# A change to a kernel

A Trainium2 kernel in raw Bass. Each change is traced through the code before it is run; then its result is given, and at the end why.

## The inputs

The reference program's inputs, by name, type and shape:

~~~text
L0_attn_x: float32 [2, 4096, 512]
L0_attn_time_maa_x: float32 [512]
L0_attn_time_maa: float32 [4, 1, 1, 512]
L0_attn_maa_w1: float32 [128, 512]
L0_attn_maa_w2: float32 [4, 32, 512]
L0_attn_decay_w1: float32 [64, 512]
L0_attn_decay_w2: float32 [64, 512]
L0_attn_aaa_w1: float32 [16, 512]
L0_attn_aaa_w2: float32 [16, 512]
L0_attn_kkk_w1: float32 [16, 512]
L0_attn_kkk_w2: float32 [16, 512]
L0_attn_gate_w1: float32 [128, 512]
L0_attn_gate_w2: float32 [128, 512]
L0_attn_ma_w1: float32 [16, 512]
L0_attn_ma_w2: float32 [16, 512]
L0_attn_mk_w1: float32 [16, 512]
L0_attn_mk_w2: float32 [16, 512]
L0_attn_time_decay: float32 [512]
L0_attn_time_faaaa: float32 [512]
L0_attn_time_aaaaa: float32 [512]
L0_attn_time_misc_a: float32 [512]
L0_attn_time_misc_k: float32 [512]
L0_attn_Wr: float32 [512, 512]
L0_attn_Wk: float32 [512, 512]
L0_attn_Wv: float32 [512, 512]
L0_attn_Wo: float32 [512, 512]
L0_attn_ln_w: float32 [512]
L0_attn_ln_b: float32 [512]
L0_ffn_weight_q: int8 [512, 512]
L0_ffn_weight_scale: float32 [512]
L0_ffn_bias: float32 [512]
~~~

## The kernel

This version passes the check below. Parts that the changes do not touch are left out, as marked.

~~~python
from contextlib import ExitStack
import concourse.bass as bass
from concourse import mybir
F32 = mybir.dt.float32
BF16 = mybir.dt.bfloat16
I32 = mybir.dt.int32
ALU = mybir.AluOpType
ACT = mybir.ActivationFunctionType
AX = mybir.AxisListType
P = 128
HS = 32
CHUNK = 32
HALF = CHUNK // 2
TB = 64
DECAY_SCALE = -0.6065306597126334
LN_EPS = 1e-5
GN_EPS = 64e-5
KK_FLOOR = 1e-24
SIG_FLOOR = 2.0 ** -60
SS_SCALE = 2.0 ** 20
LN_SS_SCALE = 20 * 0.6931471805599453
Q_EPS = 1e-6
ROUND = 1.5 * 2.0 ** 23
ONE_WA, ONE_MA, ONE_MK = 80, 112, 48
def count(i, per_tile, k):
    return i * per_tile + k
def rwkv_ffn_kernel(nc, a, out):
    B, T, C = a["x"].shape
    KB = C // P
    QH = P // HS
    NC = TB // CHUNK
    G = KB * B * NC
    GS = KB * B
    TOK = B * TB
    W = KB * TOK
    NT = T // TB
    assert TOK == P and W == 512 and C % P == 0
    with ExitStack() as ctx:
        def sb(name, shape, dt=F32):
            return ctx.enter_context(nc.sbuf_tensor(name, shape, dt))
        def sem(name):
            return ctx.enter_context(nc.semaphore(name))
# ... lines 43 to 53 left out
        AAA, MA, KKK, MK = range(4)
# ... lines 55 to 64 left out
        mask_half = sb("mask_half", [P, CHUNK])
# ... lines 66 to 81 left out
        XWA, XK, XV, XRG = range(4)
# ... lines 83 to 102 left out
        def in_spare(groups):
            lo_, hi_ = spare_used[0], spare_used[0] + groups * HS
            assert hi_ <= KB * C * 2
            spare_used[0] = hi_
            return spare[:, lo_:hi_].rearrange("p (g t) -> p g t", t=HS)
        plast = sb("plast", [P, G, 2])
        vT2 = sb("vT2", [P, G, 2, HS])
        vT = sb("vT", [P, G, HS])
        vT_raw = in_spare(G)
        v_sum = sb("v_sum", [P, G])
        qk = in_spare(G)
        qkT = sb("qkT", [P, G, HS])
        rk = sb("rk", [P, G])
        km = sb("km", [P, G, 3, CHUNK])
        first = sb("first", [P, G, 4, CHUNK])
        pw = sb("pw", [P, G, 2, CHUNK])
        pt = in_spare(G)
        te = in_spare(G)
        bt2, kt2 = (in_spare(2 * G).rearrange("p (g h) t -> p g h t", h=2) for _ in range(2))
        tx = sb("tx", [P, G, CHUNK])
        rhs_sb = sb("rhs_sb", [P, GS, HS])
        u2 = sb("u2", [P, GS, 2, HS])
        state = [sb(f"state{n}", [P, GS, HS]) for n in range(2)]
        s_old2 = sb("s_old2", [P, GS, 2, HS])
        gate = sb("gate", [P, W])
        rkv = sb("rkv", [P, W])
        xres = sb("xres", [P, C])
        y_sb, yc, ysq = sb("y_sb", [P, W]), sb("yc", [P, W]), sb("ysq", [P, W])
        gn_var = sb("gn_var", [P, G])
        gn_rstd = sb("gn_rstd", [P, W])
        bn2, mv2, rs2 = sb("bn2", [P, 6]), sb("mv2", [P, 2]), sb("rs2", [P, 2])
        x2n = sb("x2n", [P, C])
        qs = sb("qs", [P, 3])
        q_bf = sb("q_bf", [P, C], BF16)
        qT = sb("qT", [P, KB, TOK], BF16)
        x2b = sb("x2b", [P, C])
        o_sb = sb("o_sb", [P, C])
        fb = [ctx.enter_context(nc.psum_tensor(f"bank{n}", [P, 512], F32)) for n in range(4)]
        bank_a, bank_b = (ctx.enter_context(nc.psum_tensor(f"bank_{n}", [P, 1024], F32)) for n in "ab")
        MIX_BANK = (1, 3, 2, 0)
        (x_loaded, res_loaded, stored, mix_loaded, project_loaded, loaded, zeroed, pool_const, const_done, masks_done,
         ffn_done) = (
            sem(n) for n in ("x_loaded", "res_loaded", "stored", "mix_loaded", "project_loaded", "loaded", "zeroed",
                             "pool_const", "const_done", "masks_done", "ffn_done"))
        (p_xT, p_lo, p_xm, p_hid, p_hg, p_z, p_gates, p_k, p_v, p_r) = (
            sem(f"p_{n}") for n in "xT lo xm hid hg z gates k v r".split())
        (v_st1, v_shift1, v_xx, v_mix, v_xm, v_w, v_cum, v_kk, v_sqT, v_kss, v_ss, v_rn, v_kkn, v_a, v_b,
         v_wm, v_k, v_q) = (
            sem(f"v_{n}") for n in
            "st1 shift1 xx mix xm w cum kk sqT kss ss rn kkn a b wm k q".split())
        (a_xn, a_carry, a_xT, a_lo, a_hid, a_hg, a_z, a_sig, a_a, a_ma, a_mk, a_k, a_sq, a_lnsig, a_p, a_pinv,
         a_lnss, a_rn, a_ew, a_v, a_r) = (
            sem(f"a_{n}") for n in
            "xn carry xT lo hid hg z sig a ma mk k sq lnsig p pinv lnss rn ew v r".split())
        g_rs1, g_xm, g_keep, g_kp, g_kz, g_kkp = (sem(f"g_{n}") for n in "rs1 xm keep kp kz kkp".split())
        (p_sb, p_sk, p_pw, p_t4, p_t, p_rhs, p_u, p_s, p_g) = (
            sem(f"p_{n}") for n in "sb sk pw t4 t rhs u s g".split())
        (v_pl, v_vraw, v_vsum, v_vT, v_qkT, v_rk, v_blT, v_klT, v_pm, v_km, v_e, v_ptT, v_sums, v_te, v_t4, v_tx,
         v_teT, v_t, v_rhs, v_state, v_rkv) = (
            sem(f"v_{n}") for n in
            "pl vraw vsum vT qkT rk blT klT pm km e ptT sums te t4 tx teT t rhs state rkv".split())
        a_pw, a_u, a_y, a_g, a_b2, a_k2, a_vT2 = (sem(f"a_{n}") for n in "pw u y g b2 k2 vT2".split())
        g_qk, g_qkf, g_rkv = (sem(f"g_{n}") for n in "qk qkf rkv".split())
        sold = sem("sold")
        p_o, p_qT, p_ffn = (sem(f"p_{n}") for n in "o qT ffn".split())
        (v_ysqT, v_yvar, v_yrs, v_z1, v_yg, v_x2, v_st2, v_x2n, v_qs, v_q1, v_q2, v_ffn) = (
            sem(f"v_{n}") for n in "ysqT yvar yrs z1 yg x2 st2 x2n qs q1 q2 ffn".split())
        a_ysq, a_lnv, a_rstd, a_affine, a_qT = (sem(f"a_{n}") for n in "ysq lnv rstd affine qT".split())
        g_z3, g_rs2, g_x2b, g_out = (sem(f"g_{n}") for n in "z3 rs2 x2b out".split())
        x_tiles = a["x"].rearrange("b (n t) c -> n b t c", t=TB)
        out_tiles = out.rearrange("b (n t) c -> n b t c", t=TB)
        def rows(name):
            return a[name].rearrange("(k p) n -> p k n", p=P)
        R1 = a["decay_w1"].shape[1]
        R2 = a["aaa_w1"].shape[1]
        RG = a["maa_w2"].shape[1]
        LIN = 64
        assert R1 <= LIN and R2 <= 16 and RG == HS
        mix_loads = [(maa_x[:], a["time_maa_x"]), (maa[:], a["time_maa"]), (w_maa1[:], rows("maa_w1"))] + [
            (w_maa2[RG * g:RG * (g + 1), :], a["maa_w2"][g]) for g in range(4)]
        mix_padded_loads = [
            (w_hwa[:, :, 0:R1], rows("decay_w1")),
            (w_hwa[:, :, LIN:LIN + R2], rows("aaa_w1")),
# ... lines 186 to 211 left out
        MIX_LOADED = 16 * (len(mix_loads) + len(mix_padded_loads))
        PROJECT_LOADED = 16 * len(project_loads)
        LOADED = 16 * len(other_loads)
        block = ctx.enter_context(nc.Block())
        def quad(h):
            return slice(HS * h, HS * h + HS)
        def two_heads(h):
            return slice(2 * HS * h, 2 * HS * h + 2 * HS)
        def pairs(bank):
            return bank[:].rearrange("p (g j t) -> p g j t", j=2, t=CHUNK)
        RHS, OUT, NEW, SOL = range(4)
        def step_bank(c):
            return (bank_b, bank_a)[c]
        def step_part(c, part):
            return step_bank(c)[:].rearrange("p (g j t) -> p g j t", j=4, t=CHUNK)[:, :, part, :]
        POWERS = 3
        @block.sync
        def _(sp):
            def load_x(i):
                sp.wait_ge(a_xn, count(i, 1, 0))
                for b in range(B):
                    sp.dma_start(xin[b * TB:(b + 1) * TB, :], x_tiles[i, b]).then_inc(x_loaded, 16)
            def load_residual(m):
                sp.wait_ge(stored, count(m, 32, 0))
                sp.wait_ge(g_x2b, count(m, 1, 0))
                sp.wait_ge(v_x2n, count(m, 1, 0))
                for b in range(B):
                    sp.dma_start(xres[b * TB:(b + 1) * TB, :], x_tiles[m, b]).then_inc(res_loaded, 16)
            def store(m):
                sp.wait_ge(g_out, count(m, 1, 1))
                for b in range(B):
                    sp.dma_start(out_tiles[m, b], o_sb[b * TB:(b + 1) * TB, :]).then_inc(stored, 16)
            for b in range(B):
                sp.dma_start(xin[b * TB:(b + 1) * TB, :], x_tiles[0, b]).then_inc(x_loaded, 16)
            for dst, src in mix_loads:
                sp.dma_start(dst, src).then_inc(mix_loaded, 16)
            sp.wait_ge(zeroed, 2)
            for dst, src in mix_padded_loads:
                sp.dma_start(dst, src).then_inc(mix_loaded, 16)
            sp.wait_ge(zeroed, 5)
            for dst, src in project_loads:
                sp.dma_start(dst, src).then_inc(project_loaded, 16)
            for dst, src in other_loads:
                sp.dma_start(dst, src).then_inc(loaded, 16)
            for b in range(B):
                sp.dma_start(xres[b * TB:(b + 1) * TB, :], x_tiles[0, b]).then_inc(res_loaded, 16)
            for j in range(1, 4):
                load_x(j)
# ... lines 260 to 263 left out
            for n in range(NT - 4, NT):
                store(n)
                if n < NT - 1:
                    load_residual(n + 1)
            sp.wait_ge(stored, 32 * NT)
        @block.gpsimd
        def _(pool):
            steps = [0]
            def then(ins):
                steps[0] += 1
                ins.then_inc(pool_const, 1)
                pool.wait_ge(pool_const, steps[0])
            def keep(t, base, per_row, per_col, compare=ALU.is_ge, fill=0.0):
                then(pool.affine_select(out=t, in_=t, compare_op=compare, fill=fill, base=base,
                                        pattern=[[per_col, t.shape[1]]], channel_multiplier=per_row))
            def constants():
# ... lines 280 to 301 left out
                then(pool.memset(chunk_reset[:].rearrange("p (g t) -> p g t", t=CHUNK)[:, :, 0:1], 0.0))
                pool.memset(state[0][:], 0.0).then_inc(v_state, 1)
                pool.memset(xT[:, :, :, 0:1], 0.0).then_inc(const_done, 1)
            def masks():
# ... lines 306 to 322 left out
                nc.gpsimd.tensor_tensor(first[:, :, 1, HALF:], ident_half[:].unsqueeze(1).to_broadcast([P, G, HALF]),
                                        ident_half[:].unsqueeze(1).to_broadcast([P, G, HALF]),
                                        ALU.mult).then_inc(pool_const, 1)
                nc.gpsimd.tensor_tensor(aq[:, :, 2, :], ident32[:].unsqueeze(1).to_broadcast([P, G, HS]),
                                        ident32[:].unsqueeze(1).to_broadcast([P, G, HS]),
                                        ALU.mult).then_inc(masks_done, 1)
            def by_chunk(t):
                return t[:].rearrange("p (g t) -> p g t", t=CHUNK)
            def mul(out_, in0, in1):
                return nc.gpsimd.tensor_tensor(out_, in0, in1, ALU.mult)
            def add(out_, in0, in1):
                return nc.gpsimd.tensor_tensor(out_, in0, in1, ALU.add)
            def norm_rstd(i):
                pool.wait_ge(v_st1, count(i, 3, 3))
                nc.gpsimd.tensor_tensor(rs1[:, 1:2], rs1[:, 0:1], minus_half[:], ALU.pow).then_inc(g_rs1, 1)
            def mixed_inputs(i, first, last):
                for n in range(first, last + 1):
                    pool.wait_ge(v_xm, count(i, 4, n + 1))
                    add(xm[n][:], xm[n][:], xT[:, :, :, 1:]).then_inc(g_xm, 1)
            def kept_keys(i):
                pool.wait_ge(v_k, count(i, 1, 0))
                pool.wait_ge(a_a, count(i, 1, 1))
                pool.wait_ge(a_ma, count(i, 1, 1))
                mul(kept[:], ga[:], gma[:]).then_inc(g_keep, 1)
            def undecayed(i):
                pool.wait_ge(a_pinv, count(i, 1, 1))
                mul(kmod[:], by_chunk(kraw), pinv[:, :, 1:]).then_inc(g_kp, 1)
                pool.wait_ge(v_kkn, count(i, 1, 1))
                mul(kkp[:], by_chunk(kk), pinv[:, :, 1:]).then_inc(g_kkp, 1)
                pool.wait_ge(g_kp, count(i, 1, 1))
                pool.wait_ge(a_ew, count(i, 1, 1))
                mul(kmod[:], kmod[:], by_chunk(z)).then_inc(g_kz, 1)
            def bonus(m):
                pool.wait_ge(v_q, count(m, 1, 1))
                mul(qk, aq[:, :, 1, :], kt[:]).then_inc(g_qk, 1)
            def weighted_bonus(m):
                pool.wait_ge(v_qkT, count(m, 1, 1))
                by_block = qkT[:].rearrange("p (k n) t -> p k n t", k=KB)
                mul(by_block, by_block, faaaa_T[:].unsqueeze(2).to_broadcast([P, KB, B * NC, HS])).then_inc(g_qkf, 1)
            def bonus_values(m):
                pool.wait_ge(v_rk, count(m, 1, 1))
                mul(qkT[:], vT_raw, rk[:].unsqueeze(2).to_broadcast([P, G, HS])).then_inc(g_rkv, 1)
            def decayed_state(m):
                pool.wait_ge(v_pl, count(m, 1, 1))
                pool.wait_ge(v_state, count(m, NC, 1))
                pl = plast[:].rearrange("p (g c) h -> p g c h", c=NC)[:, :, 0, :].unsqueeze(3).to_broadcast(
                    [P, GS, 2, HS])
                mul(s_old2[:], state[0][:].unsqueeze(2).to_broadcast([P, GS, 2, HS]), pl).then_inc(sold, 1)
            def add_bonus(n):
                pool.wait_ge(a_affine, count(n, 1, 1))
                add(yc[:], yc[:], rkv[:]).then_inc(g_z3, 1)
            def norm2_rstd(n):
                pool.wait_ge(v_st2, count(n, 3, 3))
                nc.gpsimd.tensor_tensor(rs2[:, 1:2], rs2[:, 0:1], minus_half[:], ALU.pow).then_inc(g_rs2, 1)
            def residual_bias(n):
                add(x2b[:], xres[:], ffn_bias[:]).then_inc(g_x2b, 1)
            def finish_rows(n):
                pool.wait_ge(g_x2b, count(n, 1, 1))
                pool.wait_ge(v_ffn, count(n, 1, 1))
                add(o_sb[:], o_sb[:], x2b[:]).then_inc(g_out, 1)
            def tile_step(i, mix=True, project=True, solve=True, finish=True):
                j, m, n = i + 1, i - 1, i - 2
                if mix:
                    norm_rstd(j)
                if project:
                    kept_keys(i)
                if solve:
                    decayed_state(m)
                    bonus(m)
                if finish:
                    add_bonus(n)
                if solve:
                    weighted_bonus(m)
                if project:
                    undecayed(i)
                if solve:
                    bonus_values(m)
                if finish:
                    norm2_rstd(n)
                    residual_bias(n)
                if mix:
                    mixed_inputs(j, XWA, XRG)
                if finish:
                    finish_rows(n)
            constants()
            tile_step(-1, project=False, solve=False, finish=False)
            masks()
            tile_step(0, solve=False, finish=False)
            pool.wait_ge(masks_done, 1)
            pool.wait_ge(loaded, LOADED)
            pool.wait_ge(ffn_done, 2)
            tile_step(1, finish=False)
# ... lines 415 to 420 left out
        def _(act):
            def run(out_, in_, func, **kw):
                return nc.scalar.activation(out_, in_, func, **kw)
            def normalised(i):
                act.wait_ge(v_shift1, count(i, 1, 1))
                act.wait_ge(p_xT, count(i, 1, 0))
                run(xn[:], xin[:], ACT.Identity, scale=rs1[:, 1:2], bias=shift1[:]).then_inc(a_xn, 1)
            def front_transposed(i):
                act.wait_ge(g_xm, count(i, 4, 0))
                act.wait_ge(v_mix, count(i, 1, 0))
                run(xT[:, :, :, 0:1], xT[:, :, :, TB:TB + 1], ACT.Copy).then_inc(a_carry, 1)
                act.wait_ge(a_carry, count(i, 1, 1))
                act.wait_ge(p_xT, count(i, 1, 1))
                run(xT[:, :, :, 1:], fb[3][:].rearrange("p (k b t) -> p k b t", k=KB, b=B),
                    ACT.Copy).then_inc(a_xT, 1)
            def low_rank(i):
                act.wait_ge(p_lo, count(i, 1, 1))
                run(lo[:], fb[3][:, 0:TOK], ACT.Tanh).then_inc(a_lo, 1)
            def hidden(i, n):
                act.wait_ge(p_hid, count(i, 2, n + 1))
                if n == 0:
                    run(hid[0][0:LIN, :], fb[3][0:LIN, 0:TOK], ACT.Tanh)
                    run(hid[0][LIN:, :], fb[3][LIN:, 0:TOK], ACT.Identity, bias=one_wa[LIN:, :]).then_inc(a_hid, 1)
                else:
                    run(hid[1][0:HS, :], fb[2][0:HS, 0:TOK], ACT.Tanh)
                    run(hid[1][HS:, :], fb[2][HS:LIN, 0:TOK], ACT.Identity, bias=one_k[HS:LIN, :]).then_inc(a_hid, 1)
            def gate_hidden(i):
                act.wait_ge(p_hg, count(i, 1, 1))
                run(hid[2][:], fb[1][:, 0:TOK], ACT.Tanh).then_inc(a_hg, 1)
            def keys(i):
                act.wait_ge(p_k, count(i, 1, 1))
                act.wait_ge(g_kp, count(i, 1, 0))
                run(kraw[:], fb[0][:], ACT.Copy, scale=-1.0).then_inc(a_k, 1)
            def decay_gate(i):
                act.wait_ge(p_z, count(i, 1, 1))
                run(z[:], fb[0][:], ACT.Copy).then_inc(a_z, 1)
                run(sig[:], fb[0][:], ACT.Sigmoid).then_inc(a_sig, 1)
            def squares(i):
                act.wait_ge(v_kk, count(i, 1, 1))
                act.wait_ge(v_sqT, count(i, 1, 0))
                run(sq[:], kk[:], ACT.Square).then_inc(a_sq, 1)
            def a_gate(i):
                act.wait_ge(p_gates, count(i, 1, 1))
                act.wait_ge(v_b, count(i, 1, 0))
                run(ga[:], fb[0][:], ACT.Sigmoid, scale=-1.0).then_inc(a_a, 1)
            def ma_gate(i):
                act.wait_ge(p_gates, count(i, 1, 1))
                run(gma[:], fb[2][:], ACT.Sigmoid, scale=-1.0).then_inc(a_ma, 1)
            def mk_gate(i):
                act.wait_ge(p_gates, count(i, 1, 1))
                run(gmk[:], fb[3][:], ACT.Sigmoid).then_inc(a_mk, 1)
            def log_sigmoid(i):
                act.wait_ge(a_sig, count(i, 1, 1))
                act.wait_ge(v_w, count(i, 1, 0))
                run(lnsig[:], sig[:], ACT.Ln, bias=sig_floor[:]).then_inc(a_lnsig, 1)
            def log_squares(i):
                act.wait_ge(v_ss, count(i, 1, 1))
                run(kss[:], kss[:], ACT.Ln, scale=SS_SCALE).then_inc(a_lnss, 1)
            def exponentials(i):
                act.wait_ge(a_lnss, count(i, 1, 1))
                run(kss[:], kss[:], ACT.Exp, scale=-0.5, bias=ss_shift[:]).then_inc(a_rn, 1)
                act.wait_ge(v_cum, count(i, 1, 1))
                cum_c = cum[:].rearrange("p (g t) -> p g t", t=CHUNK)
                act.wait_ge(v_pl, count(i, 1, 0))
                run(pinv[:, :, 0:CHUNK], cum_c, ACT.Exp, scale=DECAY_SCALE).then_inc(a_pinv, 1)
                run(pdec[:, :, 0:CHUNK], cum_c, ACT.Exp, scale=-DECAY_SCALE).then_inc(a_p, 1)
            def key_decay(i):
                act.wait_ge(v_wm, count(i, 1, 1))
                run(z[:], z[:], ACT.Exp).then_inc(a_ew, 1)
            def queries(i):
                act.wait_ge(p_r, count(i, 1, 1))
                act.wait_ge(v_q, count(i, 1, 0))
                run(r_raw[:], fb[2][:].rearrange("p (g t) -> p g t", t=CHUNK), ACT.Copy).then_inc(a_r, 1)
            def values(i):
                act.wait_ge(p_v, count(i, 1, 1))
                act.wait_ge(v_vraw, count(i, 1, 0))
                run(val[:], fb[1][:], ACT.Copy).then_inc(a_v, 1)
            def power(m, k):
                act.wait_ge(p_pw, count(m, POWERS, k + 1))
                run(pw[:, :, 0, :], pairs(bank_a)[:, :, 0, :], ACT.Copy).then_inc(a_pw, 1)
            def by_parity(out_, in_):
                run(out_[:, :, 0, :], in_, ACT.Identity, scale=parity[:, 0:1])
                return run(out_[:, :, 1, :], in_, ACT.Identity, scale=parity[:, 1:2])
            def solution(m, c):
                act.wait_ge(p_u, count(m, NC, c + 1))
                by_parity(u2, step_part(c, SOL)).then_inc(a_u, 1)
            def removal_pairs(m):
                act.wait_ge(v_b, count(m, 1, 1))
                act.wait_ge(p_sb, count(m, 1, 0))
                by_parity(bt2, bt[:]).then_inc(a_b2, 1)
            def key_pairs(m):
                act.wait_ge(v_k, count(m, 1, 1))
                act.wait_ge(p_sk, count(m, 1, 0))
                by_parity(kt2, kt[:]).then_inc(a_k2, 1)
            def value_pairs(m):
                act.wait_ge(v_vT, count(m, 1, 1))
                act.wait_ge(p_s, count(m, NC, 0))
                by_parity(vT2, vT[:]).then_inc(a_vT2, 1)
            def outputs(m, c):
                act.wait_ge(v_state, count(m, NC, c + 2))
                act.wait_ge(v_z1, count(m, 1, 0))
                run(y_sb[:].rearrange("p (g c t) -> p g c t", c=NC, t=CHUNK)[:, :, c, :],
                    step_part(c, OUT), ACT.Copy).then_inc(a_y, 1)
            def output_gate(m):
                act.wait_ge(p_g, count(m, 1, 1))
                act.wait_ge(v_yg, count(m, 1, 0))
                run(gate[:], fb[2][:], ACT.Copy).then_inc(a_g, 1)
            def squared_heads(n):
                act.wait_ge(a_y, count(n, NC, NC))
                act.wait_ge(v_ysqT, count(n, 1, 0))
                run(ysq[:], y_sb[:], ACT.Square).then_inc(a_ysq, 1)
            def exp_tables():
                nc.scalar.preload_act_table_set("natural_log_exp_and_others")
            def log_variance(n):
                act.wait_ge(v_yvar, count(n, 1, 1))
                run(gn_var[:], gn_var[:], ACT.Ln, scale=1.0 / HS, bias=gn_eps[:]).then_inc(a_lnv, 1)
            def inverse_deviation(n):
                act.wait_ge(a_lnv, count(n, 1, 1))
                run(gn_var[:], gn_var[:], ACT.Exp, scale=-0.5).then_inc(a_rstd, 1)
            def head_affine(n):
                act.wait_ge(v_z1, count(n, 1, 1))
                for k in range(KB):
                    c = slice(k * TOK, (k + 1) * TOK)
                    ins = run(yc[:, c], yc[:, c], ACT.Identity, scale=ln_w[:, k:k + 1], bias=ln_b[:, k:k + 1])
                ins.then_inc(a_affine, 1)
            def quantised(n):
                act.wait_ge(p_qT, count(n, 1, 1))
                run(qT[:], fb[1][:].bitcast(BF16)[:, 0:W].rearrange("p (k t) -> p k t", k=KB),
                    ACT.Copy).then_inc(a_qT, 1)
            def tile_step(i, mix=True, project=True, solve=True, finish=True):
                j, m, n = i + 1, i - 1, i - 2
                if solve:
                    removal_pairs(m)
                    key_pairs(m)
                if project:
                    keys(i)
                if finish:
                    squared_heads(n)
                if project:
                    ma_gate(i)
                    a_gate(i)
# ... lines 562 to 583 left out
                    values(i)
                if mix:
                    front_transposed(j)
                if project:
                    log_squares(i)
                    exp_tables()
                    key_decay(i)
                    exponentials(i)
                if mix:
                    low_rank(j)
                if project:
                    queries(i)
                if solve:
                    solution(m, 0)
                    output_gate(m)
                if project:
                    gate_hidden(i)
                if solve:
                    solution(m, 1)
                if finish:
                    quantised(n)
                if mix:
                    hidden(j, 0)
                    hidden(j, 1)
                if solve:
                    outputs(m, 0)
                    outputs(m, 1)
            act.wait_ge(const_done, 1)
            tile_step(-1, project=False, solve=False, finish=False)
            tile_step(0, solve=False, finish=False)
            act.wait_ge(ffn_done, 1)
# ... lines 615 to 621 left out
        def _(dve):
            V = nc.vector
            def tt(out_, in0, in1, op):
                return V.tensor_tensor(out_, in0, in1, op)
            def by_chunk(t):
                return t[:].rearrange("p (g t) -> p g t", t=CHUNK)
# ... lines 628 to 635 left out
            def norm_shift(i):
                dve.wait_ge(g_rs1, count(i, 1, 1))
                dve.wait_ge(a_xn, count(i, 1, 0))
                V.scalar_tensor_tensor(shift1[:], mv1[:, 0:1], -1.0, rs1[:, 1:2], ALU.mult,
                                       ALU.mult).then_inc(v_shift1, 1)
            def shift_mix(i):
                dve.wait_ge(a_xT, count(i, 1, 1))
                tt(xx[:], xT[:, :, :, 0:TB], xT[:, :, :, 1:], ALU.subtract).then_inc(v_xx, 1)
                dve.wait_ge(v_xx, count(i, 1, 1))
                for k in range(KB):
                    ins = V.scalar_tensor_tensor(mix[:, k], xx[:, k], maa_x[:, k:k + 1], xT[:, k, :, 1:],
                                                 ALU.mult, ALU.add)
                ins.then_inc(v_mix, 1)
            def mixed_inputs(i, first, last):
                for n in range(first, last + 1):
                    dve.wait_ge(p_xm, count(i, 1, 1))
                    g = (1, 2, 3, 0)[n]
                    bank = fb[MIX_BANK[n]]
                    for k in range(KB):
                        ins = V.scalar_tensor_tensor(
                            xm[n][:, k], bank[:, k * TOK:(k + 1) * TOK].rearrange("p (b t) -> p b t", b=B),
                            maa[:, g, k:k + 1], xx[:, k], ALU.add, ALU.mult)
                    ins.then_inc(v_xm, 1)
            def removal_keys(i):
                dve.wait_ge(p_gates, count(i, 1, 1))
                dve.wait_ge(a_k, count(i, 1, 1))
                tt(kk[:], fb[1][:], kraw[:], ALU.subtract).then_inc(v_kk, 1)
            def decay_sums(i):
                dve.wait_ge(a_sig, count(i, 1, 1))
                V.tensor_tensor_scan(cum[:, ::-1], chunk_reset[:], sig[:, ::-1], 0.0, ALU.mult,
                                     ALU.add).then_inc(v_cum, 1)
            def key_norm(i):
                dve.wait_ge(a_sq, count(i, 1, 1))
                V.transpose(by_chunk(rn), by_chunk(sq)).then_inc(v_sqT, 1)
                dve.wait_ge(v_sqT, count(i, 1, 1))
                V.tensor_reduce(kss[:], by_chunk(rn), AX.X, ALU.add).then_inc(v_kss, 1)
                dve.wait_ge(v_kss, count(i, 1, 1))
                V.tensor_scalar(kss[:], kss[:], KK_FLOOR, None, ALU.max).then_inc(v_ss, 1)
            def key_decay(i):
                dve.wait_ge(a_lnsig, count(i, 1, 1))
                tt(z[:], z[:], lnsig[:], ALU.min).then_inc(v_w, 1)
                dve.wait_ge(v_w, count(i, 1, 1))
                dve.wait_ge(a_mk, count(i, 1, 1))
                V.scalar_tensor_tensor(z[:], z[:], -0.5, gmk[:], ALU.add, ALU.mult).then_inc(v_wm, 1)
            def removal_directions(i):
                dve.wait_ge(a_rn, count(i, 1, 1))
                V.transpose(by_chunk(rn), kss[:].unsqueeze(2).to_broadcast([P, G, CHUNK])).then_inc(v_rn, 1)
                dve.wait_ge(v_rn, count(i, 1, 1))
                tt(kk[:], kk[:], rn[:], ALU.mult).then_inc(v_kkn, 1)
            def undecayed(i):
                dve.wait_ge(g_kkp, count(i, 1, 1))
                V.scalar_tensor_tensor(bt[:], by_chunk(ga), -1.0, kkp[:], ALU.add, ALU.mult).then_inc(v_b, 1)
                dve.wait_ge(g_keep, count(i, 1, 1))
                dve.wait_ge(g_kz, count(i, 1, 1))
                V.scalar_tensor_tensor(kt[:], by_chunk(kept), -1.0, kmod[:], ALU.add, ALU.mult).then_inc(v_k, 1)
            def decayed(i):
                dve.wait_ge(v_kkn, count(i, 1, 1))
                dve.wait_ge(a_p, count(i, 1, 1))
                dve.wait_ge(p_rhs, count(i, NC, 0))
                tt(aq[:, :, 0, :], by_chunk(kk), pdec[:, :, 0:CHUNK], ALU.mult).then_inc(v_a, 1)
                dve.wait_ge(a_r, count(i, 1, 1))
                tt(aq[:, :, 1, :], r_raw[:], pdec[:, :, 1:], ALU.mult).then_inc(v_q, 1)
            def enter(m):
                dve.wait_ge(a_pinv, count(m, 1, 1))
                tt(plast[:], pinv[:, :, 0:1].to_broadcast([P, G, 2]), parity[:].unsqueeze(1).to_broadcast([P, G, 2]),
                   ALU.mult).then_inc(v_pl, 1)
            def token_major_values(m):
                dve.wait_ge(a_v, count(m, 1, 1))
                V.transpose(vT_raw, by_chunk(val)).then_inc(v_vraw, 1)
                dve.wait_ge(v_vraw, count(m, 1, 1))
                V.tensor_reduce(v_sum[:], vT_raw, AX.X, ALU.add).then_inc(v_vsum, 1)
                dve.wait_ge(v_vsum, count(m, 1, 1))
                V.scalar_tensor_tensor(vT[:], v_sum[:].unsqueeze(2).to_broadcast([P, G, HS]), -1.0 / HS, vT_raw,
                                       ALU.mult, ALU.add).then_inc(v_vT, 1)
            def token_major_keys(m):
                dve.wait_ge(v_k, count(m, 1, 1))
                V.transpose(km[:, :, 2, :], kt[:]).then_inc(v_klT, 1)
                V.transpose(first[:, :, 3, :], bt[:]).then_inc(v_blT, 1)
            def scores_b(m):
                dve.wait_ge(p_sb, count(m, 1, 1))
                tt(first[:, :, 0:3:2, :], pairs(bank_a), mask_b[:].unsqueeze(1).to_broadcast([P, G, 2, CHUNK]),
                   ALU.mult).then_inc(v_pm, 1)
                tt(first[:, :, 1, 0:HALF], pairs(bank_a)[:, :, 0, HALF:],
                   mask_half[:, 0:HALF].unsqueeze(1).to_broadcast([P, G, HALF]), ALU.mult).then_inc(v_e, 1)
                dve.wait_ge(v_pm, count(m, 1, 1))
                V.transpose(pt, first[:, :, 0, :]).then_inc(v_ptT, 1)
            def scores_k(m):
                dve.wait_ge(p_sk, count(m, 1, 1))
                tt(km[:, :, 0:2, :], pairs(bank_b), mask_k[:].unsqueeze(1).to_broadcast([P, G, 2, CHUNK]),
                   ALU.mult).then_inc(v_km, 1)
            def power(m, k):
                dve.wait_ge(p_pw, count(m, POWERS, k + 1))
                dve.wait_ge(a_pw, count(m, POWERS, k + 1))
                V.transpose(pt, pairs(bank_a)[:, :, 0, :]).then_inc(v_ptT, 1)
                before = first if k == 0 else pw
                tt(pw[:, :, 1, :], pairs(bank_a)[:, :, 1, :], before[:, :, 1, :], ALU.add).then_inc(v_sums, 1)
            def half_inverse(m):
                dve.wait_ge(p_t4, count(m, 1, 1))
                tt(te[:, :, HALF:], bank_a[:, 0:G * CHUNK].rearrange("p (g t) -> p g t", t=CHUNK)[:, :, 0:HALF],
                   pw[:, :, 1, 0:HALF], ALU.add).then_inc(v_te, 1)
                tt(pw[:, :, 1, HALF:], bank_a[:, 0:G * CHUNK].rearrange("p (g t) -> p g t", t=CHUNK)[:, :, HALF:],
                   pw[:, :, 1, HALF:], ALU.add).then_inc(v_t4, 1)
                dve.wait_ge(v_te, count(m, 1, 1))
                V.transpose(pt, te).then_inc(v_teT, 1)
                dve.wait_ge(v_t4, count(m, 1, 1))
                tt(tx[:].rearrange("p g (a t) -> p g a t", a=2),
                   pw[:, :, 1, HALF:].unsqueeze(2).to_broadcast([P, G, 2, HALF]),
                   mask_half[:].rearrange("p (a t) -> p a t", a=2).unsqueeze(1).to_broadcast([P, G, 2, HALF]),
                   ALU.mult).then_inc(v_tx, 1)
            def inverse(m):
                dve.wait_ge(p_t, count(m, 1, 1))
                dve.wait_ge(v_tx, count(m, 1, 1))
                tt(tx[:, :, HALF:], bank_a[:, 0:G * HALF].rearrange("p (g t) -> p g t", t=HALF), tx[:, :, HALF:],
                   ALU.add).then_inc(v_t, 1)
            def right_hand_sides(m, c):
                dve.wait_ge(p_rhs, count(m, NC, c + 1))
                V.transpose(rhs_sb[:], step_part(c, RHS)).then_inc(v_rhs, 1)
            def update_state(m, c):
                dve.wait_ge(p_s, count(m, NC, c + 1))
                V.transpose(state[(c + 1) % 2][:], step_part(c, NEW)).then_inc(v_state, 1)
            def decayed_state(m):
                dve.wait_ge(v_state, count(m, NC, 2))
                pl = plast[:].rearrange("p (g c) h -> p g c h", c=NC)[:, :, 1, :].unsqueeze(3).to_broadcast(
                    [P, GS, 2, HS])
                tt(s_old2[:], state[1][:].unsqueeze(2).to_broadcast([P, GS, 2, HS]), pl, ALU.mult).then_inc(sold, 1)
            def bonus_sums(m):
                dve.wait_ge(g_qkf, count(m, 1, 1))
                V.tensor_reduce(rk[:], qkT[:], AX.X, ALU.add).then_inc(v_rk, 1)
            def bonus_rows(m):
                dve.wait_ge(g_qk, count(m, 1, 1))
                V.transpose(qkT[:], qk).then_inc(v_qkT, 1)
            def bonus(m):
                dve.wait_ge(g_rkv, count(m, 1, 1))
                dve.wait_ge(g_z3, count(m, 1, 0))
                V.transpose(by_chunk(rkv), qkT[:]).then_inc(v_rkv, 1)
            def head_variance(n):
                dve.wait_ge(a_ysq, count(n, 1, 1))
                V.transpose(by_chunk(gn_rstd), by_chunk(ysq)).then_inc(v_ysqT, 1)
                dve.wait_ge(v_ysqT, count(n, 1, 1))
                V.tensor_reduce(gn_var[:], by_chunk(gn_rstd), AX.X, ALU.add).then_inc(v_yvar, 1)
            def head_norm(n):
                dve.wait_ge(a_rstd, count(n, 1, 1))
                V.transpose(by_chunk(gn_rstd), gn_var[:].unsqueeze(2).to_broadcast([P, G, CHUNK])).then_inc(v_yrs, 1)
                dve.wait_ge(v_yrs, count(n, 1, 1))
                tt(yc[:], y_sb[:], gn_rstd[:], ALU.mult).then_inc(v_z1, 1)
            def gate_heads(n):
                dve.wait_ge(g_z3, count(n, 1, 1))
                dve.wait_ge(a_g, count(n, 1, 1))
                tt(yc[:], yc[:], gate[:], ALU.mult).then_inc(v_yg, 1)
            def residual(n):
                dve.wait_ge(p_o, count(n, 1, 1))
                dve.wait_ge(res_loaded, count(n, 32, 32))
                tt(xres[:], fb[0][:], xres[:], ALU.add).then_inc(v_x2, 1)
                dve.wait_ge(v_x2, count(n, 1, 1))
                V.bn_stats(bn2[:], xres[:]).then_inc(v_st2, 1)
                dve.wait_ge(v_st2, count(n, 3, 1))
                V.memset(rs2[:], 0.0)
                V.bn_aggr(mv2[:], bn2[:]).then_inc(v_st2, 1)
                dve.wait_ge(v_st2, count(n, 3, 2))
                V.tensor_scalar(rs2[:, 0:1], mv2[:, 1:2], LN_EPS, None, ALU.add).then_inc(v_st2, 1)
            def quantiser(n):
                dve.wait_ge(g_rs2, count(n, 1, 1))
                V.tensor_scalar(x2n[:], xres[:], mv2[:, 0:1], rs2[:, 1:2], ALU.subtract, ALU.mult).then_inc(v_x2n, 1)
                dve.wait_ge(v_x2n, count(n, 1, 1))
                V.tensor_reduce(qs[:, 0:1], x2n[:], AX.X, ALU.max, apply_absolute_value=True).then_inc(v_qs, 1)
                dve.wait_ge(v_qs, count(n, 3, 1))
                V.tensor_scalar(qs[:, 1:2], qs[:, 0:1], Q_EPS, 1.0 / 127.0, ALU.max, ALU.mult).then_inc(v_qs, 1)
                dve.wait_ge(v_qs, count(n, 3, 2))
                V.reciprocal(qs[:, 2:3], qs[:, 1:2]).then_inc(v_qs, 1)
            def quantised_rows(n):
                dve.wait_ge(v_qs, count(n, 3, 3))
                V.tensor_scalar(x2n[:], x2n[:], qs[:, 2:3], ROUND, ALU.mult, ALU.add).then_inc(v_q1, 1)
                dve.wait_ge(v_q1, count(n, 1, 1))
                V.tensor_scalar(q_bf[:], x2n[:], ROUND, 127.0, ALU.subtract, ALU.min).then_inc(v_q2, 1)
            def feed_forward(n):
                dve.wait_ge(p_ffn, count(n, 1, 1))
                V.scalar_tensor_tensor(o_sb[:], fb[1][:], qs[:, 1:2], ffn_scale[:], ALU.mult,
                                       ALU.mult).then_inc(v_ffn, 1)
            def tile_step(i, mix=True, project=True, solve=True, finish=True):
                j, m, n = i + 1, i - 1, i - 2
# ... lines 816 to 847 left out
                if mix:
                    shift_mix(j)
                if solve:
                    half_inverse(m)
                    inverse(m)
                if project:
                    removal_directions(i)
                if solve:
                    right_hand_sides(m, 0)
                    bonus_sums(m)
                if finish:
                    residual(n)
                if solve:
                    update_state(m, 0)
                    decayed_state(m)
                if mix:
                    mixed_inputs(j, XWA, XWA)
                if finish:
                    quantiser(n)
                if solve:
                    right_hand_sides(m, 1)
                if finish:
                    quantised_rows(n)
                if mix:
                    mixed_inputs(j, XK, XV)
                if solve:
                    bonus(m)
                if mix:
                    mixed_inputs(j, XRG, XRG)
                if project:
                    undecayed(i)
# ... lines 879 to 891 left out
            V.memset(te, 0.0)
            V.transpose(faaaa_T[:], faaaa[:].unsqueeze(2).to_broadcast([P, KB, HS])).then_inc(ffn_done, 1)
            dve.wait_ge(masks_done, 1)
            tile_step(1, finish=False)
# ... lines 896 to 901 left out
        def _(pe):
            mm = nc.tensor.matmul
            def full(bank, weights, x, blocks, n=TOK):
                for o in blocks:
                    for k in range(KB):
                        ins = mm(bank[:, o * n:(o + 1) * n], weights[:, k, o * P:(o + 1) * P],
                                 x[:, k].rearrange("p b t -> p (b t)"), start=(k == 0), stop=(k == KB - 1))
                return ins
            def second(bank, weights, hidden, blocks):
                for o in blocks:
                    ins = mm(bank[:, o * TOK:(o + 1) * TOK], weights[:, o * P:(o + 1) * P], hidden[:],
                             start=True, stop=True)
                return ins
            def systems(groups):
                return [(n, g, quad(h)) for n, g in groups for h in range(QH)]
            ALL = systems([(g, g) for g in range(G)])
            def head_pairs(groups):
                return [(n, g, two_heads(h)) for n, g in groups for h in range(QH // 2)]
            def step_systems(c):
                return systems([(j, j * NC + c) for j in range(GS)])
            def step_pairs(c):
                return head_pairs([(j, j * NC + c) for j in range(GS)])
            def both(t):
                return t.rearrange("p h t -> p (h t)")
            def transposed_input(i):
                pe.wait_ge(a_xn, count(i, 1, 1))
                pe.wait_ge(a_mk, count(i, 1, 0))
                for k in range(KB):
                    ins = nc.tensor.transpose(fb[3][:, k * TOK:(k + 1) * TOK], xn[:, k * P:(k + 1) * P], ident[:])
                ins.then_inc(p_xT, 1)
            def low_rank(i):
                pe.wait_ge(v_mix, count(i, 1, 1))
                full(fb[3], w_maa1, mix, [0]).then_inc(p_lo, 1)
            def mixed_inputs(i):
                pe.wait_ge(a_lo, count(i, 1, 1))
                pe.wait_ge(a_hg, count(i, 1, 0))
                pe.wait_ge(a_r, count(i, 1, 0))
                pe.wait_ge(a_sig, count(i, 1, 0))
                if i >= 2:
                    pe.wait_ge(a_g, count(i - 2, 1, 1))
                if i >= 3:
                    pe.wait_ge(v_x2, count(i - 3, 1, 1))
                for o in range(KB):
                    for n in (XWA, XK, XV, XRG):
                        g = quad((1, 2, 3, 0)[n])
                        ins = mm(fb[MIX_BANK[n]][:, o * TOK:(o + 1) * TOK], w_maa2[g, o * P:(o + 1) * P], lo[g, :],
                                 start=True, stop=True)
                ins.then_inc(p_xm, 1)
            def hidden(i, n):
                x, w = ((xm[XWA], w_hwa), (xm[XK], w_hk))[n]
                pe.wait_ge(g_xm, count(i, 4, n + 1))
                pe.wait_ge(v_xm, count(i, 4, n + 2))
                full(fb[(3, 2)[n]], w, x, [0]).then_inc(p_hid, 1)
            def keys(i, blocks):
                if blocks[0] == 0:
                    pe.wait_ge(g_xm, count(i, 4, XK + 1))
                    pe.wait_ge(v_xm, count(i, 4, XRG + 1))
                ins = full(fb[0], w_k, xm[XK], blocks)
                if blocks[-1] == KB - 1:
                    ins.then_inc(p_k, 1)
            def gates(i):
# ... lines 963 to 965 left out
                if i >= 3:
                    pe.wait_ge(v_ffn, count(i - 3, 1, 1))
                for o in range(KB):
                    for n in (AAA, MA, KKK, MK):
# ... lines 970 to 975 left out
            def decay_gate(i):
                pe.wait_ge(a_a, count(i, 1, 1))
                second(fb[0], w_dec2, hid[0], range(KB)).then_inc(p_z, 1)
            def queries(i, blocks):
                if blocks[0] == 0:
                    pe.wait_ge(g_xm, count(i, 4, XRG + 1))
                    pe.wait_ge(a_ma, count(i, 1, 1))
                ins = full(fb[2], w_r, xm[XRG], blocks)
                if blocks[-1] == KB - 1:
                    ins.then_inc(p_r, 1)
            def gate_hidden(i):
                pe.wait_ge(a_v, count(i, 1, 1))
                full(fb[1], w_gate1, xm[XRG], [0]).then_inc(p_hg, 1)
            def values(i, blocks):
                if blocks[0] == 0:
                    pe.wait_ge(g_xm, count(i, 4, XV + 1))
                    pe.wait_ge(v_kk, count(i, 1, 1))
                ins = full(fb[1], w_v, xm[XV], blocks)
                if blocks[-1] == KB - 1:
                    ins.then_inc(p_v, 1)
            def output_gate(m):
                pe.wait_ge(a_hg, count(m, 1, 1))
                pe.wait_ge(a_r, min(count(m + 1, 1, 1), NT))
                second(fb[2], w_gate2, hid[2], range(KB)).then_inc(p_g, 1)
            def scores(bank, keys_):
                for n, g, q in head_pairs([(g, g) for g in range(G)]):
                    ins = mm(bank[q, 64 * n:64 * n + 64], both(keys_[q, g]),
                             both(aq[q, g, 0:2]), start=True, stop=True)
                return ins
            def scores_b(m):
                pe.wait_ge(v_q, count(m, 1, 1))
                pe.wait_ge(a_b2, count(m, 1, 1))
                pe.wait_ge(a_y, count(m, NC, 0))
                scores(bank_a, bt2).then_inc(p_sb, 1)
            def scores_k(m):
                pe.wait_ge(a_k2, count(m, 1, 1))
                scores(bank_b, kt2).then_inc(p_sk, 1)
            def power(m, k):
                if k == 0:
                    pe.wait_ge(v_e, count(m, 1, 1))
                else:
                    pe.wait_ge(v_sums, count(m, POWERS, k))
                pe.wait_ge(v_ptT, count(m, POWERS + 1, k + 1))
                source = first if k == 0 else pw
                for n, g, q in ALL:
# ... lines 1021 to 1023 left out
            def half_inverse(m):
                pe.wait_ge(v_sums, count(m, POWERS, POWERS))
                pe.wait_ge(v_ptT, count(m, POWERS + 1, POWERS + 1))
                for n, g, q in ALL:
                    ins = mm(bank_a[q, CHUNK * n:CHUNK * (n + 1)], pt[q, g, :], pw[q, g, 1, :], start=True, stop=True)
                ins.then_inc(p_t4, 1)
            def inverse(m):
                pe.wait_ge(v_teT, count(m, 1, 1))
                pe.wait_ge(v_t4, count(m, 1, 1))
                for n, g, q in ALL:
                    ins = mm(bank_a[q, HALF * n:HALF * (n + 1)], pt[q, g, :], pw[q, g, 1, HALF:], start=True, stop=True)
                ins.then_inc(p_t, 1)
            def from_values(m, c):
                bank = step_bank(c)
                if c == 0:
                    pe.wait_ge(a_vT2, count(m, 1, 1))
                    pe.wait_ge(v_klT, count(m, 1, 1))
                    pe.wait_ge(v_km, count(m, 1, 1))
                if c == 1:
                    pe.wait_ge(v_t, count(m, 1, 1))
# ... lines 1044 to 1046 left out
            def from_state(m, c):
                bank = step_bank(c)
                pe.wait_ge(sold, count(m, NC, c + 1))
                for j, g, q in step_pairs(c):
                    ins = mm(bank[q, 4 * CHUNK * j:4 * CHUNK * j + 3 * CHUNK], both(s_old2[q, j]),
                             aq[q, g].rearrange("p j t -> p (j t)"), start=False, stop=False, skip_group_check=True)
                ins.then_inc(p_rhs, 1)
# ... lines 1054 to 1079 left out
            def quantised(n):
                pe.wait_ge(v_q2, count(n, 1, 1))
                pe.wait_ge(v_xm, min(count(n + 3, 4, XWA + 1), 4 * NT))
                pe.wait_ge(a_hg, min(count(n + 2, 1, 1), NT))
                for k in range(KB):
                    ins = nc.tensor.transpose(fb[1][:].bitcast(BF16)[:, k * TOK:(k + 1) * TOK],
                                              q_bf[:, k * P:(k + 1) * P], ident_bf[:])
                ins.then_inc(p_qT, 1)
            def feed_forward(n):
                pe.wait_ge(a_qT, count(n, 1, 1))
                for k in range(KB):
                    ins = mm(fb[1][:], qT[:, k, :], w_ffn[:, k, :], start=(k == 0), stop=(k == KB - 1))
                ins.then_inc(p_ffn, 1)
# ... lines 1093 to 1172 left out
def kernel(**inputs):
# ... lines 1174 to 1176 left out
    def turned(v):
        return np.ascontiguousarray(np.asarray(v).T)
    def by_channel(v):
        v = np.asarray(v)
        v = v.reshape(*v.shape[:-1], v.shape[-1] // P, P)
        return np.ascontiguousarray(np.moveaxis(v, -1, 0))
# ... lines 1183 to 1197 left out
    for n, v in laid.items():
        arrays[f"in_{n}"] = v
        args[n] = nc.dram_tensor(f"in_{n}", v.shape, mybir.dt.from_np(v.dtype), kind="ExternalInput").ap()
    out = nc.dram_tensor("out", laid["x"].shape, F32, kind="ExternalOutput").ap()
# ... lines 1202 to 1205 left out
~~~

## The check

Each version is built for the chip and then run in the instruction-level simulator with its race detector on. The run must end, and the outputs must be finite and agree with the reference within bounds. A version can fail by a data race, a semaphore race, a deadlock, NaN or inf, wrong values, a read of memory that it has not written, or a refusal by the build. The simulator fills memory that was never written with NaN and refuses most reads of bytes that still belong to an earlier tile.

## Change 1, to the kernel above

~~~diff
--- before.py
+++ after.py
@@ -131,6 +131,7 @@
         gn_var = sb("gn_var", [P, G])
         gn_rstd = sb("gn_rstd", [P, W])
         bn2, mv2, rs2 = sb("bn2", [P, 6]), sb("mv2", [P, 2]), sb("rs2", [P, 2])
+        shift2 = sb("shift2", [P, 1])
         x2n = sb("x2n", [P, C])
         qs = sb("qs", [P, 3])
         q_bf = sb("q_bf", [P, C], BF16)
@@ -157,17 +158,17 @@
         g_rs1, g_xm, g_keep, g_kp, g_kz, g_kkp = (sem(f"g_{n}") for n in "rs1 xm keep kp kz kkp".split())
         (p_sb, p_sk, p_pw, p_t4, p_t, p_rhs, p_u, p_s, p_g) = (
             sem(f"p_{n}") for n in "sb sk pw t4 t rhs u s g".split())
-        (v_pl, v_vraw, v_vsum, v_vT, v_qkT, v_rk, v_blT, v_klT, v_pm, v_km, v_e, v_ptT, v_sums, v_te, v_t4, v_tx,
+        (v_pl, v_vraw, v_vsum, v_vT, v_qkT, v_rk, v_blT, v_klT, v_pm, v_km, v_e, v_ptT, v_sums, v_te, v_t4,
          v_teT, v_t, v_rhs, v_state, v_rkv) = (
             sem(f"v_{n}") for n in
-            "pl vraw vsum vT qkT rk blT klT pm km e ptT sums te t4 tx teT t rhs state rkv".split())
+            "pl vraw vsum vT qkT rk blT klT pm km e ptT sums te t4 teT t rhs state rkv".split())
         a_pw, a_u, a_y, a_g, a_b2, a_k2, a_vT2 = (sem(f"a_{n}") for n in "pw u y g b2 k2 vT2".split())
-        g_qk, g_qkf, g_rkv = (sem(f"g_{n}") for n in "qk qkf rkv".split())
+        g_qk, g_qkf, g_rkv, g_tx = (sem(f"g_{n}") for n in "qk qkf rkv tx".split())
         sold = sem("sold")
         p_o, p_qT, p_ffn = (sem(f"p_{n}") for n in "o qT ffn".split())
-        (v_ysqT, v_yvar, v_yrs, v_z1, v_yg, v_x2, v_st2, v_x2n, v_qs, v_q1, v_q2, v_ffn) = (
-            sem(f"v_{n}") for n in "ysqT yvar yrs z1 yg x2 st2 x2n qs q1 q2 ffn".split())
-        a_ysq, a_lnv, a_rstd, a_affine, a_qT = (sem(f"a_{n}") for n in "ysq lnv rstd affine qT".split())
+        (v_ysqT, v_yvar, v_yrs, v_z1, v_yg, v_x2, v_st2, v_shift2, v_qs, v_q1, v_q2, v_ffn) = (
+            sem(f"v_{n}") for n in "ysqT yvar yrs z1 yg x2 st2 shift2 qs q1 q2 ffn".split())
+        a_ysq, a_lnv, a_rstd, a_affine, a_qT, a_x2n = (sem(f"a_{n}") for n in "ysq lnv rstd affine qT x2n".split())
         g_z3, g_rs2, g_x2b, g_out = (sem(f"g_{n}") for n in "z3 rs2 x2b out".split())
         x_tiles = a["x"].rearrange("b (n t) c -> n b t c", t=TB)
         out_tiles = out.rearrange("b (n t) c -> n b t c", t=TB)
@@ -234,7 +235,7 @@
             def load_residual(m):
                 sp.wait_ge(stored, count(m, 32, 0))
                 sp.wait_ge(g_x2b, count(m, 1, 0))
-                sp.wait_ge(v_x2n, count(m, 1, 0))
+                sp.wait_ge(a_x2n, count(m, 1, 0))
                 for b in range(B):
                     sp.dma_start(xres[b * TB:(b + 1) * TB, :], x_tiles[m, b]).then_inc(res_loaded, 16)
             def store(m):
@@ -352,6 +353,13 @@
                 pool.wait_ge(g_kp, count(i, 1, 1))
                 pool.wait_ge(a_ew, count(i, 1, 1))
                 mul(kmod[:], kmod[:], by_chunk(z)).then_inc(g_kz, 1)
+            def spread_inverse(m):
+                pool.wait_ge(v_t4, count(m, 1, 1))
+                pool.wait_ge(p_u, count(m, NC, 0))
+                nc.gpsimd.tensor_tensor(tx[:].rearrange("p g (a t) -> p g a t", a=2),
+                   pw[:, :, 1, HALF:].unsqueeze(2).to_broadcast([P, G, 2, HALF]),
+                   mask_half[:].rearrange("p (a t) -> p a t", a=2).unsqueeze(1).to_broadcast([P, G, 2, HALF]),
+                   ALU.mult).then_inc(g_tx, 1)
             def bonus(m):
                 pool.wait_ge(v_q, count(m, 1, 1))
                 mul(qk, aq[:, :, 1, :], kt[:]).then_inc(g_qk, 1)
@@ -393,6 +401,7 @@
                     add_bonus(n)
                 if solve:
                     weighted_bonus(m)
+                    spread_inverse(m)
                 if project:
                     undecayed(i)
                 if solve:
@@ -543,6 +552,10 @@
                     c = slice(k * TOK, (k + 1) * TOK)
                     ins = run(yc[:, c], yc[:, c], ACT.Identity, scale=ln_w[:, k:k + 1], bias=ln_b[:, k:k + 1])
                 ins.then_inc(a_affine, 1)
+            def normalised_rows(n):
+                act.wait_ge(v_shift2, count(n, 1, 1))
+                act.wait_ge(v_q2, count(n, 1, 0))
+                run(x2n[:], xres[:], ACT.Identity, scale=rs2[:, 1:2], bias=shift2[:]).then_inc(a_x2n, 1)
             def quantised(n):
                 act.wait_ge(p_qT, count(n, 1, 1))
                 run(qT[:], fb[1][:].bitcast(BF16)[:, 0:W].rearrange("p (k t) -> p k t", k=KB),
@@ -596,6 +609,8 @@
                 if solve:
                     solution(m, 0)
                     output_gate(m)
+                if finish:
+                    normalised_rows(n)
                 if project:
                     gate_hidden(i)
                 if solve:
@@ -737,14 +752,9 @@
                    pw[:, :, 1, HALF:], ALU.add).then_inc(v_t4, 1)
                 dve.wait_ge(v_te, count(m, 1, 1))
                 V.transpose(pt, te).then_inc(v_teT, 1)
-                dve.wait_ge(v_t4, count(m, 1, 1))
-                tt(tx[:].rearrange("p g (a t) -> p g a t", a=2),
-                   pw[:, :, 1, HALF:].unsqueeze(2).to_broadcast([P, G, 2, HALF]),
-                   mask_half[:].rearrange("p (a t) -> p a t", a=2).unsqueeze(1).to_broadcast([P, G, 2, HALF]),
-                   ALU.mult).then_inc(v_tx, 1)
             def inverse(m):
                 dve.wait_ge(p_t, count(m, 1, 1))
-                dve.wait_ge(v_tx, count(m, 1, 1))
+                dve.wait_ge(g_tx, count(m, 1, 1))
                 tt(tx[:, :, HALF:], bank_a[:, 0:G * HALF].rearrange("p (g t) -> p g t", t=HALF), tx[:, :, HALF:],
                    ALU.add).then_inc(v_t, 1)
             def right_hand_sides(m, c):
@@ -793,10 +803,13 @@
                 V.bn_aggr(mv2[:], bn2[:]).then_inc(v_st2, 1)
                 dve.wait_ge(v_st2, count(n, 3, 2))
                 V.tensor_scalar(rs2[:, 0:1], mv2[:, 1:2], LN_EPS, None, ALU.add).then_inc(v_st2, 1)
+            def norm2_shift(n):
+                dve.wait_ge(g_rs2, count(n, 1, 1))
+                dve.wait_ge(a_x2n, count(n, 1, 0))
+                V.scalar_tensor_tensor(shift2[:], mv2[:, 0:1], -1.0, rs2[:, 1:2], ALU.mult,
+                                       ALU.mult).then_inc(v_shift2, 1)
             def quantiser(n):
-                dve.wait_ge(g_rs2, count(n, 1, 1))
-                V.tensor_scalar(x2n[:], xres[:], mv2[:, 0:1], rs2[:, 1:2], ALU.subtract, ALU.mult).then_inc(v_x2n, 1)
-                dve.wait_ge(v_x2n, count(n, 1, 1))
+                dve.wait_ge(a_x2n, count(n, 1, 1))
                 V.tensor_reduce(qs[:, 0:1], x2n[:], AX.X, ALU.max, apply_absolute_value=True).then_inc(v_qs, 1)
                 dve.wait_ge(v_qs, count(n, 3, 1))
                 V.tensor_scalar(qs[:, 1:2], qs[:, 0:1], Q_EPS, 1.0 / 127.0, ALU.max, ALU.mult).then_inc(v_qs, 1)
@@ -860,6 +873,8 @@
                 if solve:
                     update_state(m, 0)
                     decayed_state(m)
+                if finish:
+                    norm2_shift(n)
                 if mix:
                     mixed_inputs(j, XWA, XWA)
                 if finish:
~~~

### Trace

1. The diff, hunk by hunk.
   - SBUF: adds `shift2` [P,1].
   - Semaphores: `v_tx` and `v_x2n` go; `g_tx`, `v_shift2` and `a_x2n` come.
   - SP `load_residual`: the wait on `v_x2n` becomes one on `a_x2n`.
   - Pool: new `spread_inverse(m)` reads `pw` and `mask_half` and writes `tx`. It is called after `weighted_bonus(m)`.
   - ACT: new `normalised_rows(n)` reads `xres`, `rs2`, `shift2` and writes `x2n`. It is called after `output_gate(m)`, before `gate_hidden(i)`.
   - DVE: the `tx` product leaves `half_inverse` with its `v_t4` wait, and `inverse` waits on `g_tx`.
   - DVE: new `norm2_shift(n)` is called after `decayed_state(m)`; `quantiser` loses its normalising op.

2. Legality. `spread_inverse` has only SBUF operands, so GpSimd's lack of PSUM access does not matter. Its shapes are [P,16,2,16] (KB=4, B=2, NC=2, G=16), three free dims, like Pool's `decayed_state`. `normalised_rows` takes a [P,1] scale and bias, as `normalised` does. By the Trainium skill, identity is among the cheap functions present in every table set, so `exp_tables()` still leaves a valid table. `norm2_shift` repeats the form of `norm_shift`. The new SBUF tensor holds 4 bytes per partition. The semaphore lists add up to about 130, one more than before.

3. Is `pw` ready when Pool reads it? The last write of `pw[:, :, 1, HALF:]` is the DVE add ending `.then_inc(v_t4, 1)`. Pool waits `count(m, 1, 1)`: 1 for m=0, 2 for m=1, NT for the last. Closed. `mask_half` is made by Pool; the making lines are left out. Pool waits `masks_done` before `tile_step(1)`, the first step with solve, and DVE waits on the same value before its own use of it.

4. Can `pw` be overwritten under Pool's read? The next DVE writer of that half is `power(m+1, 0)`. In between, DVE executes `dve.wait_ge(g_tx, count(m, 1, 1))` in `inverse(m)`. ACT writes only `pw[:, :, 0, :]`. PE only reads. Closed.

5. Can Pool overwrite `tx` while tile m-1 still uses it? DVE formerly had `update_state(m-1, 1)` between. Now Pool waits `p_u` at `count(m, NC, 0)`: 0, 2, 4, up to 2(NT-1), so both solves of the earlier tile have finished. The reader of `tx` is left out, but `p_u` is the solve's completion. The earlier DVE write `tx[:, :, HALF:]` is ordered through `v_t`, waited for in `from_values(m, 1)`, then PE, then `p_u`. Closed on the printed lines.

6. The waits removed with the block: `v_t4` on DVE guarded only the moved op. PE `inverse` keeps its own wait on `v_t4`, and DVE `inverse` reads `tx` after `g_tx`. A DVE consumer of `tx` before that is not printed.

7. Does Pool's new wait close a cycle? `spread_inverse(m)` needs DVE to reach `half_inverse(m)`. Before it, Pool needs `v_qkT` and `a_affine(n)`. `bonus_rows` and `head_norm` are not among the DVE calls printed from `shift_mix(j)` on. `bonus_sums(m)` already needed both through Pool's order, so they must lie in the omitted earlier calls. Behind the new wait stands `undecayed(i)`. Its `g_kp` reaches ACT only in the next tile's `keys`; its `g_kkp` already needed `removal_directions(i)`, which follows `inverse(m)` on DVE. `shift_mix(j)` needs ACT `front_transposed(j)`, whose `g_xm` wait is for the previous tile. No cycle appears.

8. Are the inputs of `normalised_rows(n)` written? `v_x2` precedes `bn_stats`; the `v_st2` values 3n+1 to 3n+3 lead to Pool's pow and `g_rs2`; DVE waits for that and then increments `v_shift2`. ACT waits `v_shift2` at n+1. So `xres`, `rs2[:, 1:2]` and `shift2` are all complete, by semaphores rather than issue order.

9. Overwrites on that path.
   - `x2n`: the last reader of tile n-1 is the op with `v_q2`; ACT waits for n.
   - `xres`: SP waits `a_x2n` at m before loading tile m, so ACT has read tile m-1; Pool's read has `g_x2b`; `bn_stats` precedes by the chain of step 8.
   - `rs2`: the next `V.memset(rs2[:], 0.0)` in `residual(n+1)` follows, on DVE, `quantiser(n)` with its wait on `a_x2n` at n+1.
   - `shift2`: rewritten after `a_x2n` reaches n.
   - The in-place op on `x2n` in `quantised_rows` follows `v_qs`, which follows the reduction, which follows `a_x2n`.

10. Does ACT's new wait block something DVE needs first? `v_shift2(n)` needs `residual(n)` (`p_o(n)`), `update_state(m, 0)` (`p_s`), and Pool up to `norm2_rstd(n)`. Pool there needs `a_pinv`, `a_ew` and `v_rk`; `exponentials(i)` and `key_decay(i)` precede on ACT, while `removal_directions(i)` and `bonus_sums(m)` precede on DVE. `p_s(m, 0)` needs `a_u` of `solution(m, 0)`, earlier on ACT.

11. What stands behind it on ACT? `solution(m, 1)` needs `right_hand_sides(m, 1)`, later on DVE anyway, and `quantised(n)` needs the quantiser. The open place is `gate_hidden(i)`: PE `mixed_inputs(j)` waits `a_hg` at `count(j, 1, 0)` = i+1, so it now stalls until `v_shift2(n)`. If PE issued it before `p_o(n)` or `p_s(m, 0)`, there would be a cycle. It also waits `v_x2` at j-3 = n, so it follows `p_o(n)`; and `a_g` at j-2 = m, whose ACT op follows `solution(m, 0)`, so it follows `p_u(m, 0)`. Its place against `p_s(m, 0)` lies in PE's omitted `tile_step`. DVE's order, with `update_state(m, 0)` before `mixed_inputs(j, XWA, XWA)`, agrees with `p_s` first but does not prove it.

12. Edges. The step i=NT+1 has only finish, n=NT-1; each new call is under the same flag as its partners, so counts end at NT on both sides. Step 1 has finish off, and no finish wait is met.

13. Values. `xres * rstd - mean * rstd` equals the removed `(xres - mean) * rstd` up to fp32 rounding; at most a rare quantiser tie moves by one step. The `tx` product is the same arithmetic.

14. Weighing. Every buffer hazard traced above closes by a printed wait. The riskiest access is ACT's read of `rs2` and `xres`, closed by `dve.wait_ge(a_x2n, count(n, 1, 1))` and SP's `a_x2n` wait. The residual doubt is a deadlock through `a_hg` in step 11, which the printed order makes unlikely. The forecast is a pass.

Verdict before the run: it passes the check (chance of passing: 80 in 100).

### Result

The version passed the check.

## Why change 1 passed

A near version deadlocked:

~~~text
DeadlockException: Deadlock detected!
simulate(): machine quiescent with 20 timeline(s) still parked — deadlock:
  core 0 I-101: parked on SemWait { wait: SyncWait { sync_type: semaphore, id: 139, ant_name: Some("a_xn"), wait_mode: sem_ge_imm, wait_value: Some(4), wait_reg: None }, receive_overhead_ns: 0 }
  core 0 I-10475: parked on SemWait { wait: SyncWait { sync_type: semaphore, id: 205, ant_name: Some("g_tx"), wait_mode: sem_ge_imm, wait_value: Some(1), wait_reg: None }, receive_overhead_ns: 7 }
[cut]
~~~

From that version to this one:

~~~diff
--- before.py
+++ after.py
@@ -402,8 +402,8 @@
                 if solve:
                     weighted_bonus(m)
+                    spread_inverse(m)
                 if project:
                     undecayed(i)
                 if solve:
-                    spread_inverse(m)
                     bonus_values(m)
                 if finish:
~~~

The weak place is Pool's call order in `tile_step`. On DVE, `inverse(m)` waits `dve.wait_ge(g_tx, count(m, 1, 1))`, and only afterwards does the same queue reach `removal_directions(i)`, whose `v_kkn` increment Pool's `undecayed(i)` awaits with `pool.wait_ge(v_kkn, count(i, 1, 1))`. The increment of `g_tx` must therefore stand before `undecayed(i)` on Pool. Here `spread_inverse(m)` directly follows `weighted_bonus(m)`, so `g_tx` is raised first.

The near version put `undecayed(i)` first. At i=1, m=0, Pool would wait for `v_kkn` at 2. DVE would stand in `inverse(0)`, waiting for `g_tx` at 1, which Pool would raise only later. The message shows that wait: I-10475, `g_tx`, value 1. Pool's parked wait lies in the cut part of the message; the pairing with `v_kkn` follows from the printed code. The wait for `a_xn` at 4 is a likely bystander: `normalised(3)` belongs to a step never reached.

The deciding rule comes from the code: each engine's queue halts at its own waits. The remaining inputs of the new op close too: `v_t4` orders the `pw` read, and `p_u` orders reuse of `tx`, as far as printed.

The trace in hindsight. The forecast was right. Step 7 decided it: it places `undecayed(i)` behind the new wait and notes that `g_kkp` already needed `removal_directions(i)`, which follows `inverse(m)` on DVE. That is the cycle the near version closed by reversing the Pool order.

Recounted, the semaphores go from 131 to 132.

Step 5 (the reader of `tx`, the place of `update_state(m-1, 1)` and of `p_u`), step 11 (PE's order) and step 12 (the last driver calls) rested on left-out lines. The pass settles step 11's doubt about `a_hg` for the simulator run; hardware is not run.

To carry over. When an op is moved to another engine's queue, check that its increment precedes any wait on that queue whose producer stands, on the consumer's queue, behind the consumer's wait for that increment.
